# A change to a kernel

A Trainium2 kernel in raw Bass for eight cores. Each change is traced through the code before it is run; then its result is given, and at the end why.

## The inputs

The reference program's inputs, by name, type and shape, before any split over the cores:

~~~text
L0_attn_x: float32 [4, 1024, 256]
L0_attn_g_norm: float32 [256]
L0_attn_Wq: float32 [256, 2048]
L0_attn_Wkv: float32 [256, 256]
L0_attn_Wout: float32 [2048, 256]
L0_attn_g_out: float32 [256]
L0_ffn_w_gate: int8 [256, 1024]
L0_ffn_w_up: int8 [256, 1024]
L0_ffn_w_down: int8 [1024, 256]
L0_ffn_s_gate: float32 [1024]
L0_ffn_s_up: float32 [1024]
L0_ffn_s_down: float32 [256]
~~~

## The kernel

This version passes the check below. Parts that the changes do not touch are left out, as marked.

~~~python
import concourse.bass as bass
from concourse import mybir
from contextlib import ExitStack
CORES = 8
def bass_mqa_postln_swiglu_core(nc, x, g_norm, w_q, w_kv, w_out, g_out,
                                w_gate, w_up, w_down, s_gate, s_up, s_down, out):
    F32, F32R, I8 = mybir.dt.float32, mybir.dt.float32r, mybir.dt.int8
    ALU, ACT, AX = mybir.AluOpType, mybir.ActivationFunctionType, mybir.AxisListType
    w_gate, w_up, w_down = (w.bitcast(I8) for w in (w_gate, w_up, w_down))
    P = 128
    T, D = x.shape
    OWN = out.shape[0]
    DH = w_kv.shape[1] // 2
    H = w_q.shape[1] // DH
    INTER = w_gate.shape[1]
    assert DH == P and D == 2 * P and T == 2 * OWN
    C = D // P
    NT, HT = T // P, OWN // P
    W = 2 * OWN
    UH = NT // 2
    PAIRS = H // 2
    STEPS = 2 * UH
    UNITS = PAIRS * STEPS
    NB = 4
    AHEAD = 2
    KO = INTER // P
    NF = 4
    LAG = 4
    B = 32
    QUADS = P // B
    TURNED = 2 * PAIRS - 5
    LN_EPS, L2_EPS, SCALE = 1e-5, 1e-12, 16.0
    Q_EPS = L2_EPS / (SCALE * SCALE)
    PASSES = ((0, 1), (1, 0), (0, 0))
    SPLIT = 3
    WHOLE = H - SPLIT
    ITEMS = WHOLE + 2 * SPLIT
    LAST = UNITS - SPLIT * UH
    FULL = UNITS - 4
    HQ = OWN // 2
    PT = HT // 2
    HALVES = 2
    AT_Q, AT_DEN_ODD, AT_Y_ODD, AT_Y_EVEN = 0, 1, 2, 6
    AT_SCALE, AT_TURN, AT_MOVED, AT_QT = (1, 2), (1, 2), (4, 6), (4, 7)
# ... lines 45 to 48 left out
    with ExitStack() as top:
        def sem(name):
            return top.enter_context(nc.semaphore(name))
        def sb(name, shape, dt, where=None):
            return (where or top).enter_context(nc.sbuf_tensor(name, shape, dt))
        ps_s = [top.enter_context(nc.psum_tensor(f"ps_s{i}", [P, W], F32)) for i in range(2)]
        ps_aux = top.enter_context(nc.psum_tensor("ps_aux", [P, W], F32))
        ps_out = top.enter_context(nc.psum_tensor("ps_out", [P, W], F32))
        ident = sb("ident", [P, P], F32)
        half_neg = sb("half_neg", [P, NT], F32)
        ln_eps, k_eps, q_eps = (sb(f"{n}_eps", [P, NT], F32) for n in ("ln", "k", "q"))
# ... lines 60 to 67 left out
        k_sumsq = sb("k_sumsq", [P, NT], F32)
        k_sumsq_eps = sb("k_sumsq_eps", [P, NT], F32)
        k_rnorms = sb("k_rnorms", [P, NT], F32)
# ... lines 71 to 88 left out
        den_parts = sb("den_parts", [P, 2, QUADS, HT], F32)
        den_kept = [nc.dram_tensor(f"den_kept{i}", [P, QUADS * HT], F32).ap() for i in range(2)]
# ... lines 91 to 103 left out
            k32 = sb("k32", [P, NT, DH], F32, early)
            k_sq = sb("k_sq", [P, NT, DH], F32, early)
# ... lines 106 to 108 left out
        wd = sb("w_down", [P, KO, D], F32R)
# ... lines 110 to 117 left out
        h32 = [sb(f"h32_{i}", [P, HQ], F32) for i in range(NF)]
# ... lines 119 to 125 left out
        wkv_hi, wkv_lo, wq_hi, wq_lo, wo_hi, wo_lo = map(sem, ("wkv_hi", "wkv_lo", "wq_hi", "wq_lo", "wo_hi", "wo_lo"))
        x_stats, x_mv, x_eps, x_rstd, x_hat = map(sem, ("x_stats", "x_mv", "x_eps", "x_rstd", "x_hat"))
        xt_mm, xt_hi, xt_lo = map(sem, ("xt_mm", "xt_hi", "xt_lo"))
        kv_mm, k_squared, v_hi, v_lo, v_joined, k_sum, k_eps_added, k_rnorm, k_normed = map(
            sem, ("kv_mm", "k_squared", "v_hi", "v_lo", "v_joined", "k_sum", "k_eps_added", "k_rnorm", "k_normed"))
        kt_mm, kt_hi, kt_lo = map(sem, ("kt_mm", "kt_hi", "kt_lo"))
        q_mm, q_squared, q_copied, q_sum, q_eps_added, q_rnorm, q_normed = map(
            sem, ("q_mm", "q_squared", "q_copied", "q_sum", "q_eps_added", "q_rnorm", "q_normed"))
        qt_mm, qt_hi, qt_lo = map(sem, ("qt_mm", "qt_hi", "qt_lo"))
        q_scaled, q_turned = map(sem, ("q_scaled", "q_turned"))
        sum_added, p_turned, den_summed, den_stored, den_moved = map(
            sem, ("sum_added", "p_turned", "den_summed", "den_stored", "den_moved"))
        qt_moved = [sem(f"qt_moved{hd}") for hd in range(2)]
        MOVED = 16 * QUADS
        s_mm, p_done, p_lo_done, pv_mm = map(sem, ("s_mm", "p_done", "p_lo_done", "pv_mm"))
        half_done, half_folded = map(sem, ("half_done", "half_folded"))
        a_done, p_summed = map(sem, ("a_done", "p_summed"))
        den_mm, den_sum, den_inv, ot_hi, ot_lo, y_mm, y_added = map(
            sem, ("den_mm", "den_sum", "den_inv", "ot_hi", "ot_lo", "y_mm", "y_added"))
        post_step, post_mv, post_eps, post_rstd, x2_done = map(
            sem, ("post_step", "post_mv", "post_eps", "post_rstd", "x2_done"))
        f_cast, x2t_mm, x2t_hi, x2t_lo = map(sem, ("f_cast", "x2t_mm", "x2t_hi", "x2t_lo"))
        gu_mm, silu_done, h_done, h_hi, down_mm = map(sem, ("gu_mm", "silu_done", "h_done", "h_hi", "down_mm"))
        y_scaled, y_sum, y_mv, y_eps, y_rstd, y_done, y_stored = map(
            sem, ("y_scaled", "y_sum", "y_mv", "y_eps", "y_rstd", "y_done", "y_stored"))
        h_lo = [sem(f"h_lo{u}") for u in range(HALVES * KO)]
        y_stats = [sem(f"y_stats{t}") for t in range(HT)]
        CONSTS, F_DMAS, F_CASTS = 6, 6, 6
        AT_START, AT_X = 11, (2, 4)
        def item_of(n):
            if n < LAST:
                return n // UH, n % UH
            return WHOLE + (n - LAST) // 2, (n - LAST) % 2
        def columns(e):
            if e < WHOLE:
                return slice(0, OWN)
            g = (e - WHOLE) // SPLIT
            return slice(g * HQ, (g + 1) * HQ)
        def head(e):
            return e if e < WHOLE else WHOLE + (e - WHOLE) % SPLIT
        def tiles(e):
            return range(columns(e).start // P, columns(e).stop // P)
        def bank(e):
            c = columns(e)
            return slice((e % 2) * OWN + c.start, (e % 2) * OWN + c.stop)
        def units_done(e):
            return UH * (e + 1) if e < WHOLE else LAST + 2 * (e - WHOLE + 1)
        def den_ps(e):
            start = 0 if e < WHOLE else OWN
            return ps_aux[:, start:start + P * len(tiles(e))].rearrange("p (t n) -> p t n", n=P)
        def y_ps(e):
            return ps_aux if e < ITEMS - 1 else ps_out
        def half(i):
            return slice(i * HT, (i + 1) * HT)
        def keys(i):
            return slice(i * OWN, (i + 1) * OWN)
        def x_tiles(g):
            return (x_own, x_other)[g // 2][:, (g % 2) * PT:(g % 2 + 1) * PT, :]
        def x_cols(g):
            return slice(g * HQ, (g + 1) * HQ)
        def xt_ps(g):
            return (ps_s[0], ps_aux)[g // 2][:, (g % 2) * OWN:(g % 2 + 1) * OWN].rearrange("p (c t) -> p c t", c=C)
        def q_step(k, hd=1):
            return hd + 1 if k == 0 else k + 2
        def q_sums(of, k, hd):
            return of[:, :] if k else of[:, :].rearrange("p (t h) -> p h t", h=2)[:, hd]
        def adds(e):
            return 2 * min(e, 2 * (PAIRS - 2))
        def by_pe(k):
            return k in (0, PAIRS - 1)
        def pe_turns(k, hd):
            return hd + 1 if k == 0 else 2 + hd + 1
        def dma_turns(k):
            return k if k < PAIRS - 1 else PAIRS - 2
        def q_blocks(hd):
            return q32[:, :].rearrange("p (t h j b) -> p h j t b", h=2, t=HT, b=B)[:, hd]
        def turned(hd):
            return q_turns[:, hd, :].rearrange("p (j t b) -> p j t b", j=QUADS, t=HT)
        def moved(hd):
            return qT32[:, hd, :].rearrange("p (i t b) -> p t i b", i=QUADS, t=HT)
        def by_tile(of):
            return of.rearrange("p (t i b) -> p t i b", t=HT, i=QUADS)
        def q_units(of, k, hd):
            return (of[:, :].rearrange("p (n d) -> p n d", d=DH) if k else
                    of[:, :].rearrange("p (t h d) -> p h t d", h=2, d=DH)[:, hd])
        def down_out(t):
            return (ps_out, ps_aux)[t // PT][:, (t % PT) * OWN:(t % PT) * OWN + D]
        def x2t_ps(g):
            return (ps_s[1], ps_aux)[g][:, OWN:W].rearrange("p (c t) -> p c t", c=C)
        def gate_up_ps(u, m):
            start = (u % 2) * OWN + m * HQ
            return ps_s[(u // 2) % 2][:, start:start + HQ]
        def chunk(u):
            return divmod(u, KO)
        block = top.enter_context(nc.Block())
        @block.sync
        def _(sp):
# ... lines 223 to 240 left out
            def wq_load(k):
                sp.wait_ge(wq_lo, k - 1)
                sp.dma_start(wq_raw[k % 2][:, :, :], wq_v[k]).then_inc(wq_loaded[k % 2], 16)
            def wo_load(k):
                sp.wait_ge(wo_lo, k - 1)
                sp.dma_start(wo_raw[k % 2][:, :, :], wo_v[k]).then_inc(wo_loaded[k % 2], 16)
            def q_move(k, hd):
# ... lines 248 to 250 left out
                for i in range(QUADS):
                    sp.dma_start(qT32[:, hd, i * P:(i + 1) * P],
                                 q_turns[i * B:(i + 1) * B, hd, :].rearrange("a (j n) -> a j n", j=QUADS)).then_inc(qt_moved[hd], 16)
            def den_move(e):
                sp.wait_ge(den_summed, e + 1)
                if e >= 2:
                    sp.wait_ge(den_sum, e - 1)
                sp.dma_start(den_kept[e % 2], den_quads[:, e % 2, :]).then_inc(den_stored, 16)
                sp.wait_ge(den_stored, 16 * (e + 1))
                for i in range(QUADS):
                    sp.dma_start(den_parts[:, e % 2, i, :], den_kept[e % 2][i * B:(i + 1) * B, :].rearrange("a (j t) -> j a t", j=QUADS)).then_inc(den_moved, 16)
            wq_load(2)
            wo_load(2)
            wq_load(3)
            for k in range(PAIRS - 2):
                if k >= 1:
                    den_move(2 * k - 1)
# ... lines 268 to 279 left out
        def _(pool):
            nc.gpsimd.memset(ident[:, :], 0.0).then_inc(const_ready, 1)
            nc.gpsimd.memset(half_neg[:, :], -0.5).then_inc(const_ready, 1)
            for to, eps in ((ln_eps, LN_EPS), (k_eps, L2_EPS), (q_eps, Q_EPS)):
                nc.gpsimd.memset(to[:, :], eps).then_inc(const_ready, 1)
            pool.wait_ge(const_ready, CONSTS - 1)
            nc.gpsimd.affine_select(out=ident[:, :], in_=ident[:, :], compare_op=ALU.not_equal, fill=1.0,
                                    base=0, pattern=[[-1, P]], channel_multiplier=1).then_inc(const_ready, 1)
            def rsqrt(to, eps_to, of, eps, cols, ready, added, done, value):
                n = cols.stop - cols.start
                pool.wait_ge(ready, value)
                nc.gpsimd.tensor_tensor(eps_to[:, cols], of, eps[:, 0:n], ALU.add).then_inc(added, 1)
                pool.wait_ge(added, value)
                nc.gpsimd.tensor_tensor(to[:, cols], eps_to[:, cols], half_neg[:, 0:n], ALU.pow).then_inc(done, 1)
            def x_rstds(g):
                tiles_g = slice(g * PT, (g + 1) * PT)
                rsqrt(rstd, var_eps, mv[:, tiles_g, 1], ln_eps, tiles_g, x_mv, x_eps, x_rstd, g + 1)
            def k_rsqrt(i):
                rsqrt(k_rnorms, k_sumsq_eps, k_sumsq[:, half(i)], k_eps, half(i), k_sum, k_eps_added, k_rnorm, i + 1)
            def q_rsqrt(k, hd=1):
                pool.wait_ge(q_sum, q_step(k, hd))
                n = NT if k else HT
                nc.gpsimd.tensor_tensor(q_sums(sumsq_eps, k, hd), q_sums(sumsq, k, hd), q_eps[:, 0:n], ALU.add).then_inc(q_eps_added, 1)
                pool.wait_ge(q_eps_added, q_step(k, hd))
                nc.gpsimd.tensor_tensor(q_sums(rnorm, k, hd), q_sums(sumsq_eps, k, hd), half_neg[:, 0:n], ALU.pow).then_inc(q_rnorm, 1)
            def wq_split(k):
                pool.wait_ge(wq_hi, k + 1)
                nc.gpsimd.tensor_tensor(wq[k % 2][1][:, :, :], wq_raw[k % 2][:, :, :], wq[k % 2][0][:, :, :], ALU.subtract).then_inc(wq_lo, 1)
            for g in range(2):
                x_rstds(g)
            for g in range(2, NT // PT):
                x_rstds(g)
            q_rsqrt(0, 0)
            q_rsqrt(0, 1)
            k_rsqrt(0)
            pool.wait_ge(q_normed, 2)
            wq_split(1)
            k_rsqrt(1)
            def last_unit(e):
                pool.wait_ge(a_done, adds(e) + 2)
                pool.wait_ge(p_done, UH * (e + 1))
                nc.gpsimd.dma_start(sum_a[:, :], p32[UH - 1][:, :], accum_op=ALU.add).then_inc(sum_added, 16)
            for k in range(PAIRS - 1):
                q_rsqrt(k + 1)
                if k < PAIRS - 2:
                    last_unit(2 * k)
                    last_unit(2 * k + 1)
            def row_rstds(g, i):
                cols = slice(g * PT, (g + 1) * PT)
                rsqrt(rstd, var_eps, mv[:, cols, 1], ln_eps, cols, post_mv, post_eps, post_rstd, 2 * g + i + 1)
            for g in range(HALVES):
                for i in range(2):
                    row_rstds(g, i)
            for t in range(HT):
                rsqrt(rstd, var_eps, mv[:, t:t + 1, 1], ln_eps, slice(t, t + 1), y_mv, y_eps, y_rstd, t + 1)
        @block.scalar
        def _(act):
            def wq_split(k):
                act.wait_ge(wq_loaded[k % 2], 16 * (k // 2 + 1))
                if k >= 2:
                    act.wait_ge(q_mm, k - 1)
                act.activation(wq[k % 2][0][:, :, :], wq_raw[k % 2][:, :, :], ACT.Copy).then_inc(wq_hi, 1)
            def wo_split(k):
                act.wait_ge(wo_loaded[k % 2], 16 * (k // 2 + 1))
                if k >= 2:
                    act.wait_ge(y_mm, 2 * (k - 1))
                act.activation(wo[k % 2][0][:, :, :], wo_raw[k % 2][:, :, :], ACT.Copy).then_inc(wo_hi, 1)
            def cast(i):
                if i < 4:
                    to, of = wg[i // 2][:, i % 2, :], wi8[i // 2][:, i % 2, :]
                else:
                    to, of = (w[:, (i - 4) * (KO // 2):(i - 3) * (KO // 2), :] for w in (wd, wd8))
                act.activation(to, of, ACT.Copy).then_inc(f_cast, 1)
            def x_evac(g):
                act.wait_ge(xt_mm, g + 1)
                for c in range(C):
                    ins = act.activation(xnT[0][:, c, x_cols(g)], xt_ps(g)[:, c, :], ACT.Copy, scale=g_col[:, c:c + 1])
                ins.then_inc(xt_hi, 1)
            def kv_evac(i, ps):
                act.wait_ge(kv_mm, i + 1)
                kv = ps[:, :].rearrange("p (t n) -> p t n", n=2 * DH)
                act.activation(k_sq[:, half(i), :], kv[:, :, 0:DH], ACT.Square).then_inc(k_squared, 1)
                act.activation(v[0][:, half(i), :], kv[:, :, DH:2 * DH], ACT.Copy).then_inc(v_hi, 1)
            def kt_evac(i, ps):
                act.wait_ge(kt_mm, i + 1)
                act.activation(kT[0][:, keys(i)], ps, ACT.Copy).then_inc(kt_hi, 1)
            def q_evac(k, ps):
                act.wait_ge(q_mm, k + 1)
                if k >= 2:
                    act.wait_ge(q_turned, 2 * (k - 1))
                for hd in range(1 if k else 2):
                    act.activation(q_units(q_sq, k, hd), q_units(ps, k, hd), ACT.Square).then_inc(q_squared, 1)
                if by_pe(k):
                    act.activation(q32[:, :].rearrange("p (u a j) -> p u a j", a=B, j=QUADS),
                                   ps[:, :].rearrange("p (u j a) -> p u a j", a=B, j=QUADS), ACT.Copy).then_inc(q_copied, 1)
                else:
                    act.activation(q32[:, :], ps[:, :], ACT.Copy).then_inc(q_copied, 1)
            def q_scale(k, hd):
                act.wait_ge(q_rnorm, q_step(k))
# ... lines 379 to 383 left out
            def qt_moved_evac(k, hd):
                act.wait_ge(qt_moved[hd], MOVED * dma_turns(k))
                act.activation(by_tile(qT[k % 2][0][:, hd, :]), moved(hd), ACT.Copy).then_inc(qt_hi, 1)
            def qt_evac(k, hd, ps):
                act.wait_ge(qt_mm, pe_turns(k, hd))
                act.activation(qT[k % 2][0][:, hd, :], ps, ACT.Copy).then_inc(qt_hi, 1)
            def exps(n):
                act.wait_ge(s_mm, n + 1)
                if n >= NB:
                    act.wait_ge(pv_mm, n + 1 - NB)
                    e, j = item_of(n - NB)
                    if e < 2 * (PAIRS - 2) and j == UH - 1:
                        act.wait_ge(sum_added, 16 * (e + 1))
                    elif e < WHOLE:
                        act.wait_ge(a_done, adds(e) + max(j, 1))
                    else:
                        act.wait_ge(half_done, e - WHOLE + 1)
                if n >= FULL:
                    act.activation(p32[n % NB][:, :], ps_s[n % 2][:, :], ACT.Exp, scale=SCALE).then_inc(p_done, 1)
                    return
                act.activation(p32[n % NB][:, :], ps_s[n % 2][:, :], ACT.Exp, scale=SCALE)
                act.activation(p_hi[n % NB][:, :], ps_s[n % 2][:, :], ACT.Exp, scale=SCALE).then_inc(p_done, 1)
            def out_split(e):
                act.wait_ge(pv_mm, units_done(e))
                if e >= 2:
                    act.wait_ge(y_mm, e - 1)
                act.activation(oT[e % 2][0][:, columns(e)], ps_out[:, bank(e)], ACT.Copy).then_inc(ot_hi, 1)
            act.dma_start(g_col[:, :], g_norm.rearrange("(c p) -> p c", p=P), allow_slow_non_contiguous=True).then_inc(g_loaded, 16)
            wq_split(0)
            act.wait_ge(g_loaded, 16)
            x_evac(0)
            act.wait_ge(wkv_loaded, 16)
            act.activation(wkv[0][:, :, :], wkv_raw[:, :, :], ACT.Copy).then_inc(wkv_hi, 1)
            x_evac(1)
            q_evac(0, ps_s[1])
            x_evac(2)
            kv_evac(0, ps_out)
            qt_evac(0, 0, ps_s[0][:, 0:OWN])
            x_evac(3)
            wq_split(1)
            qt_evac(0, 1, ps_s[1][:, OWN:W])
            kt_evac(0, ps_s[1][:, 0:OWN])
            kv_evac(1, ps_aux)
            exps(0)
            kt_evac(1, ps_out[:, OWN:W])
            exps(1)
            wo_split(0)
            for k in range(PAIRS - 2):
                for s in range(STEPS):
                    n = STEPS * k + s + AHEAD
                    if s == 0 and k >= 1:
                        out_split(2 * k - 1)
                    if s == 0 and k + 2 < PAIRS:
# ... lines 437 to 473 left out
            def x2_evac(g):
                act.wait_ge(x2t_mm, g + 1)
                act.activation(x2T[0][:, :, g * HQ:(g + 1) * HQ], x2t_ps(g), ACT.Copy).then_inc(x2t_hi, 1)
            def hidden_hi(u):
                g, o = chunk(u)
                act.wait_ge(h_done, u + 1)
                act.activation(h[0][:, o, g * HQ:(g + 1) * HQ], h32[u % NF][:, :], ACT.Copy).then_inc(h_hi, 1)
            x2_evac(0)
            out_split(ITEMS - 1)
            for u in range(HALVES * KO):
                if u == KO:
                    x2_evac(1)
                    hidden_hi(u - 1)
                act.wait_ge(gu_mm, u + 1)
                if u >= NF:
                    act.wait_ge(h_done, u - NF + 1)
                act.activation(silu[u % NF][:, :], gate_up_ps(u, 0), ACT.Silu, scale=sg_col[:, u % KO:u % KO + 1]).then_inc(silu_done, 1)
                if u % KO:
                    hidden_hi(u - 1)
            hidden_hi(HALVES * KO - 1)
        @block.vector
        def _(dve):
            def x_norm(g):
                dve.wait_ge(x_loaded[g], 16)
                for t in range(PT):
                    ins = nc.vector.bn_stats(stats[:, g * PT + t, :], x_tiles(g)[:, t, :])
                ins.then_inc(x_stats, 1)
                dve.wait_ge(x_stats, g + 1)
                for t in range(g * PT, (g + 1) * PT):
                    ins = nc.vector.bn_aggr(mv[:, t, :], stats[:, t, :])
                ins.then_inc(x_mv, 1)
# ... lines 505 to 511 left out
            def x_split(g):
                dve.wait_ge(xt_hi, g + 1)
                for c in range(C):
                    ins = nc.vector.scalar_tensor_tensor(out=xnT[1][:, c, x_cols(g)], in0=xt_ps(g)[:, c, :],
                                                         scalar=g_col[:, c:c + 1], in1=xnT[0][:, c, x_cols(g)],
                                                         op0=ALU.mult, op1=ALU.subtract)
                ins.then_inc(xt_lo, 1)
            def k_norm_sum(i):
                dve.wait_ge(k_squared, i + 1)
                nc.vector.tensor_reduce(k_sumsq[:, half(i)], k_sq[:, half(i), :], AX.X, ALU.add).then_inc(k_sum, 1)
            def k_norm(i, ps):
                dve.wait_ge(k_rnorm, i + 1)
                dve.wait_ge(v_hi, i + 1)
                k = ps[:, :].rearrange("p (t s j a) -> p t s a j", s=2, j=QUADS, a=B)[:, :, 0]
                nc.vector.tensor_tensor(k32[:, half(i), :].rearrange("p t (a j) -> p t a j", j=QUADS), k,
                                        k_rnorms[:, half(i)].unsqueeze(2).unsqueeze(3).broadcast_to((P, HT, B, QUADS)), ALU.mult).then_inc(k_normed, 1)
            def v_split(i, ps):
                dve.wait_ge(v_hi, i + 1)
                kv = ps[:, :].rearrange("p (t n) -> p t n", n=2 * DH)
                nc.vector.tensor_tensor(v[1][:, half(i), :], kv[:, :, DH:2 * DH], v[0][:, half(i), :], ALU.subtract).then_inc(v_lo, 1)
            def v_join():
                dve.wait_ge(v_lo, 2)
                nc.vector.tensor_tensor(v32[:, :, :], v[0][:, :, :], v[1][:, :, :], ALU.add).then_inc(v_joined, 1)
            def kt_split(i, ps):
                dve.wait_ge(kt_hi, i + 1)
                nc.vector.tensor_tensor(kT[1][:, keys(i)], ps, kT[0][:, keys(i)], ALU.subtract).then_inc(kt_lo, 1)
            def q_norm_sum(k, hd=1):
                dve.wait_ge(q_squared, q_step(k, hd))
                if k >= 1:
                    dve.wait_ge(q_rnorm, q_step(k - 1))
                nc.vector.tensor_reduce(q_sums(sumsq, k, hd), q_units(q_sq, k, hd), AX.X, ALU.add).then_inc(q_sum, 1)
            def q_turn(k, hd):
                dve.wait_ge(q_scaled, 2 * (k - 1) + hd + 1)
                if k >= 2:
                    dve.wait_ge(qt_moved[hd], MOVED * (k - 1))
                nc.vector.transpose(turned(hd), q_blocks(hd)).then_inc(q_turned, 1)
            def qt_moved_split(k, hd):
                dve.wait_ge(qt_hi, 2 * k + hd + 1)
                nc.vector.tensor_tensor(by_tile(qT[k % 2][1][:, hd, :]), moved(hd), by_tile(qT[k % 2][0][:, hd, :]), ALU.subtract).then_inc(qt_lo, 1)
            def q_norm(k, hd=1):
                dve.wait_ge(q_rnorm, q_step(k, hd))
                dve.wait_ge(q_copied, k + 1)
                n = NT if k else HT
                nc.vector.tensor_tensor(q_units(q32, k, hd), q_units(q32, k, hd),
                                        q_sums(rnorm, k, hd).unsqueeze(2).broadcast_to((P, n, DH)), ALU.mult).then_inc(q_normed, 1)
            def qt_split(k, hd, ps):
                dve.wait_ge(qt_hi, 2 * k + hd + 1)
                nc.vector.tensor_tensor(qT[k % 2][1][:, hd, :], ps, qT[k % 2][0][:, hd, :], ALU.subtract).then_inc(qt_lo, 1)
            def p_split(n):
                dve.wait_ge(p_done, n + 1)
                if n >= NB:
                    dve.wait_ge(pv_mm, n + 1 - NB)
                nc.vector.tensor_tensor(p_lo[n % NB][:, :], p32[n % NB][:, :], p_hi[n % NB][:, :], ALU.subtract).then_inc(p_lo_done, 1)
            def sum_first_units(e):
                if e >= 1:
                    dve.wait_ge(p_summed, e)
                nc.vector.tensor_tensor(sum_a[:, :], p32[0][:, :], p32[1][:, :], ALU.add).then_inc(a_done, 1)
            def sum_unit(e, j):
                dve.wait_ge(a_done, adds(e) + j - 1)
                nc.vector.tensor_tensor(sum_a[:, :], sum_a[:, :], p32[j][:, :], ALU.add).then_inc(a_done, 1)
            def sum_fold(e):
                if e < 2 * (PAIRS - 2):
                    dve.wait_ge(sum_added, 16 * (e + 1))
                else:
                    dve.wait_ge(a_done, adds(e) + 3)
                if e >= TURNED + 2:
                    dve.wait_ge(den_mm, e - 1 - TURNED)
                elif e >= 2:
                    dve.wait_ge(p_turned, e - 1)
                nc.vector.tensor_tensor(p_sum[e % 2][:, :], sum_a[:, 0:OWN], sum_a[:, OWN:W], ALU.add).then_inc(p_summed, 1)
            def wq_split(k):
                dve.wait_ge(wq_hi, k + 1)
                nc.vector.tensor_tensor(wq[k % 2][1][:, :, :], wq_raw[k % 2][:, :, :], wq[k % 2][0][:, :, :], ALU.subtract).then_inc(wq_lo, 1)
            def wo_split(k):
                dve.wait_ge(wo_hi, k + 1)
                nc.vector.tensor_tensor(wo[k % 2][1][:, :, :], wo_raw[k % 2][:, :, :], wo[k % 2][0][:, :, :], ALU.subtract).then_inc(wo_lo, 1)
            def den_turn(e):
                dve.wait_ge(p_summed, e + 1)
                if e >= 1:
                    dve.wait_ge(den_summed, e)
                nc.vector.transpose(fold_b[:, :], p_sum[e % 2][:, :]).then_inc(p_turned, 1)
                dve.wait_ge(p_turned, e + 1)
                nc.vector.tensor_reduce(den_quads[:, e % 2, :].rearrange("p (j t) -> p t j", j=QUADS),
                                        fold_b[:, :].rearrange("p (t j b) -> p t j b", j=QUADS, b=B), AX.X, ALU.add).then_inc(den_summed, 1)
            def den_inverse(e):
                ts = tiles(e)
                if e < TURNED:
                    dve.wait_ge(den_moved, 16 * QUADS * (e + 1))
                    nc.vector.tensor_reduce(den[:, e % 2, :], den_parts[:, e % 2, :, :].rearrange("p i t -> p t i"), AX.X, ALU.add).then_inc(den_sum, 1)
                else:
                    dve.wait_ge(den_mm, e + 1 - TURNED)
                    nc.vector.tensor_reduce(den[:, e % 2, ts.start:ts.stop], den_ps(e), AX.X, ALU.add).then_inc(den_sum, 1)
                dve.wait_ge(den_sum, e + 1)
                nc.vector.reciprocal(rden[:, e % 2, ts.start:ts.stop], den[:, e % 2, ts.start:ts.stop]).then_inc(den_inv, 1)
            def out_split(e):
                dve.wait_ge(ot_hi, e + 1)
                nc.vector.tensor_tensor(oT[e % 2][1][:, columns(e)], ps_out[:, bank(e)], oT[e % 2][0][:, columns(e)], ALU.subtract).then_inc(ot_lo, 1)
            def y_tile(e, t):
# ... lines 610 to 613 left out
                return nc.vector.scalar_tensor_tensor(out=acc_y[:, t, :], in0=ps, scalar=r, in1=acc_y[:, t, :], op0=ALU.mult, op1=ALU.add)
            def y_add(e):
                dve.wait_ge(y_mm, e + 1)
                dve.wait_ge(den_inv, e + 1)
                if e >= 1:
                    dve.wait_ge(y_added, e)
                for t in tiles(e):
                    ins = y_tile(e, t)
                ins.then_inc(y_added, 1)
# ... lines 623 to 640 left out
            x_split(2)
            k_norm_sum(0)
            qt_split(0, 0, ps_s[0][:, 0:OWN])
            q_norm(0, 1)
            k_norm(0, ps_out)
            x_split(3)
            kt_split(0, ps_s[1][:, 0:OWN])
            v_split(0, ps_out)
            qt_split(0, 1, ps_s[1][:, OWN:W])
            k_norm_sum(1)
            k_norm(1, ps_aux)
            v_split(1, ps_aux)
            p_split(0)
            kt_split(1, ps_out[:, OWN:W])
            v_join()
            p_split(1)
            sum_first_units(0)
            wo_split(0)
            for k in range(PAIRS - 2):
                for s in range(STEPS):
                    n = STEPS * k + s + AHEAD
                    if s == 0:
                        if k >= 1:
                            out_split(2 * k - 1)
                        q_norm_sum(k + 1)
                    if s == 2 and k >= 1:
                        den_inverse(2 * k - 1)
                        y_add(2 * k - 1)
                    if s == UH:
                        out_split(2 * k)
                    if s == AT_QT[1]:
                        qt_moved_split(k + 1, 1)
                    if s == AT_Y_EVEN:
                        den_inverse(2 * k)
                        y_add(2 * k)
                    p_split(n)
                    if s in AT_TURN:
                        q_turn(k + 1, AT_TURN.index(s))
                    if s == AT_QT[0]:
                        qt_moved_split(k + 1, 0)
                    if s == 0:
                        if k >= 1:
                            den_turn(2 * k - 1)
                        sum_unit(2 * k, 2)
                    if s == UH - 1:
                        sum_fold(2 * k)
                        den_turn(2 * k)
                        sum_first_units(2 * k + 1)
                    if s == UH:
                        sum_unit(2 * k + 1, 2)
                    if s == STEPS - 1:
                        sum_fold(2 * k + 1)
                    if s == UH + 1:
                        if k + 2 < PAIRS:
# ... lines 695 to 709 left out
            def rows_stats(g, after):
                return rows_step(g, after, lambda t: nc.vector.bn_stats(stats[:, t, :], acc_y[:, t, :]))
# ... lines 712 to 734 left out
            def sum_half(e):
# ... lines 736 to 739 left out
                first = NB * (i % 2) // 2
                nc.vector.tensor_tensor(sum_b[:, :], p32[first][:, :], p32[first + 1][:, :], ALU.add).then_inc(half_done, 1)
            def fold_half(e):
                i = e - WHOLE
                dve.wait_ge(half_done, i + 1)
                dve.wait_ge(p_summed, e)
                nc.vector.tensor_tensor(fold_b[:, :], sum_b[:, 0:OWN], sum_b[:, OWN:W], ALU.add).then_inc(half_folded, 1)
                dve.wait_ge(half_folded, i + 1)
                dve.wait_ge(den_mm, e - 1 - TURNED)
                nc.vector.tensor_tensor(p_sum[e % 2][:, 0:HQ], fold_b[:, 0:HQ], fold_b[:, HQ:OWN], ALU.add).then_inc(p_summed, 1)
            k, n = PAIRS - 2, LAST - UH
            out_split(2 * k - 1)
# ... lines 752 to 809 left out
            def hidden(u):
                dve.wait_ge(silu_done, u + 1)
                if u >= NF:
                    dve.wait_ge(h_lo[u - NF], 1)
                nc.vector.scalar_tensor_tensor(out=h32[u % NF][:, :], in0=gate_up_ps(u, 1), scalar=su_col[:, u % KO:u % KO + 1],
                                               in1=silu[u % NF][:, :], op0=ALU.mult, op1=ALU.mult).then_inc(h_done, 1)
            def hidden_lo(u):
                g, o = chunk(u)
                dve.wait_ge(h_hi, u + 1)
                to = slice(g * HQ, (g + 1) * HQ)
                nc.vector.tensor_tensor(h[1][:, o, to], h32[u % NF][:, :], h[0][:, o, to], ALU.subtract).then_inc(h_lo[u], 1)
            dve.wait_ge(f_loaded, 16 * F_DMAS)
            den_inverse(ITEMS - 1)
# ... lines 823 to 846 left out
            def y_scale(t):
                dve.wait_ge(down_mm, t + 1)
                nc.vector.tensor_tensor(y[:, t, :], down_out(t), sd_b[:, :], ALU.mult).then_inc(y_scaled, 1)
            def y_residual(t):
                dve.wait_ge(y_scaled, t + 1)
                nc.vector.tensor_tensor(y[:, t, :], y[:, t, :], x2[:, t, :], ALU.add).then_inc(y_sum, 1)
            def y_moments(t):
                dve.wait_ge(y_sum, t + 1)
                nc.vector.bn_stats(stats[:, t, :], y[:, t, :]).then_inc(y_stats[t], 1)
                dve.wait_ge(y_stats[t], 1)
                nc.vector.bn_aggr(mv[:, t, :], stats[:, t, :]).then_inc(y_mv, 1)
            def y_norm(t):
                dve.wait_ge(y_rstd, t + 1)
                nc.vector.tensor_scalar(y[:, t, :], y[:, t, :], mv[:, t, 0:1], rstd[:, t:t + 1], ALU.subtract, ALU.mult).then_inc(y_done, 1)
            for u in range(KO, 2 * KO):
                hidden(u)
# ... lines 863 to 867 left out
                if u > KO:
                    hidden_lo(u - 1)
                if u == KO + 2:
                    y_scale(1)
                    y_residual(1)
                if u == KO + 3:
                    y_moments(1)
                if u in (KO + 4, KO + 5):
                    y_norm(u - KO - 4)
            hidden_lo(2 * KO - 1)
            for t in range(PT, HT):
                y_scale(t)
                y_residual(t)
                y_moments(t)
            for t in range(PT, HT):
                y_norm(t)
        @block.tensor
        def _(pe):
# ... lines 886 to 891 left out
            def kv_project(i, ps, ts):
                pe.wait_ge(wkv_lo, 1)
                for t in ts:
                    if t % PT == 0:
                        pe.wait_ge(xt_lo, (i * HT + t) // PT + 1)
                    for c in range(C):
                        for m, (a, w) in enumerate(PASSES):
                            ins = pe.matmul(ps[:, t * 2 * DH:(t + 1) * 2 * DH], xnT[a][:, c, (i * HT + t) * P:(i * HT + t + 1) * P],
                                            wkv[w][:, c, :], start=(c == 0 and m == 0), stop=(c == C - 1 and m == 2))
                if ts.stop == HT:
                    ins.then_inc(kv_mm, 1)
            def k_transpose(i, ps):
                pe.wait_ge(k_normed, i + 1)
                for t in range(HT):
                    ins = pe.transpose(ps[:, t * P:(t + 1) * P], k32[:, i * HT + t, :], ident[:, :])
                ins.then_inc(kt_mm, 1)
            def q_project(k, ps):
                pe.wait_ge(wq_lo, k + 1)
                for t in range(HT):
                    if k == 0 and t % PT == 0:
                        pe.wait_ge(xt_lo, t // PT + 1)
                    for c in range(C):
                        for m, (a, w) in enumerate(PASSES):
                            ins = pe.matmul(ps[:, t * 2 * DH:(t + 1) * 2 * DH], xnT[a][:, c, t * P:(t + 1) * P],
                                            wq[k % 2][w][:, c, :], start=(c == 0 and m == 0), stop=(c == C - 1 and m == 2))
                ins.then_inc(q_mm, 1)
            def q_transpose(k, hd, ps):
                pe.wait_ge(q_normed, hd + 1 if k == 0 else 3)
                for t in range(HT):
                    ins = pe.transpose(ps[:, t * P:(t + 1) * P], q32[:, (2 * t + hd) * DH:(2 * t + hd + 1) * DH], ident[:, :])
                ins.then_inc(qt_mm, 1)
            def scores(n):
                k, hd = divmod(head(item_of(n)[0]), 2)
                if n < LAST and n % UH == 0:
                    pe.wait_ge(qt_lo, n // UH + 1)
                if LAST <= n < LAST + 2 * SPLIT and n % 2 == 0:
                    pe.wait_ge(qt_lo, head(item_of(n)[0]) + 1)
                if n == 0:
                    pe.wait_ge(kt_lo, 1)
                if n == UH // 2:
                    pe.wait_ge(kt_lo, 2)
                if n >= 2:
                    pe.wait_ge(p_done, n - 1)
                q, per = columns(item_of(n)[0]), W // len(tiles(item_of(n)[0])) // P
                j0 = per * item_of(n)[1]
                for j in range(per):
                    for m, (a, w) in enumerate(PASSES):
                        ins = pe.matmul(ps_s[n % 2][:, j * (W // per):(j + 1) * (W // per)], kT[a][:, (j0 + j) * P:(j0 + j + 1) * P],
                                        qT[k % 2][w][:, hd, q], start=(m == 0), stop=(m == 2))
                ins.then_inc(s_mm, 1)
            def second(n):
# ... lines 943 to 950 left out
                if n in (0, UH // 2):
                    pe.wait_ge(v_lo, 1 if n == 0 else 2)
                if i == 0 and e >= 2:
                    pe.wait_ge(ot_lo, e - 1)
# ... lines 955 to 969 left out
            def project(e):
                pe.wait_ge(ot_lo, e + 1)
                k, hd = divmod(head(e), 2)
                pe.wait_ge(wo_lo, k + 1)
                if TURNED <= e < ITEMS - 1:
                    pe.wait_ge(den_inv, e + 1)
                for i, t in enumerate(tiles(e)):
                    for m, (a, w) in enumerate(PASSES):
                        ins = pe.matmul(y_ps(e)[:, i * D:(i + 1) * D], oT[e % 2][a][:, t * P:(t + 1) * P],
                                        wo[k % 2][w][:, hd, :], start=(m == 0), stop=(m == 2))
                ins.then_inc(y_mm, 1)
            def warm_up(count, ps, of):
                for n in range(count):
                    pe.matmul(ps, of[:, 0:P], of[:, 0:OWN], start=True, stop=True)
# ... lines 984 to 1004 left out
            for k in range(PAIRS - 2):
                for s in range(STEPS):
                    n = STEPS * k + s
                    if s == AT_Q:
                        if k >= 1:
                            pe.wait_ge(y_added, 2 * k - 1)
                        else:
                            pe.wait_ge(k_normed, 2)
                            pe.wait_ge(v_lo, 2)
                        q_project(k + 1, ps_aux)
                    scores(n + AHEAD)
                    if s == AT_Y_ODD and k >= 1:
                        pe.wait_ge(q_copied, k + 2)
                        project(2 * k - 1)
# ... lines 1019 to 1030 left out
            def gate_up(u):
                g, o = chunk(u)
                if o == 0:
                    pe.wait_ge(x2t_lo, g + 1)
                if u >= NF:
                    pe.wait_ge(h_done, u - NF + 1)
                for m in range(2):
                    for c in range(C):
                        for a in (1, 0):
                            ins = pe.matmul(gate_up_ps(u, m), wg[m][:, c, o * P:(o + 1) * P], x2T[a][:, c, g * HQ:(g + 1) * HQ],
                                            start=(c == 0 and a == 1), stop=(c == C - 1 and a == 0))
                ins.then_inc(gu_mm, 1)
            def down(u):
                g, o = chunk(u)
                pe.wait_ge(h_lo[u], 1)
                if u == 0:
                    pe.wait_ge(y_added, ITEMS)
                for t in range(g * PT, (g + 1) * PT):
                    for a in (1, 0):
                        ins = pe.matmul(down_out(t), h[a][:, o, t * P:(t + 1) * P], wd[:, o, :],
                                        start=(o == 0 and a == 1), stop=(o == KO - 1 and a == 0))
                    if o == KO - 1:
                        ins.then_inc(down_mm, 1)
            k, n = PAIRS - 2, LAST - UH
            pe.wait_ge(y_added, 2 * k - 1)
            q_project(k + 1, ps_aux)
            scores(n + 2)
            second(n)
# ... lines 1059 to 1113 left out
            for u in range(HALVES * KO):
# ... lines 1115 to 1120 left out
                if u == KO:
                    down(KO - 1)
                if u == 0:
                    denominators(ITEMS - 1)
                    project(ITEMS - 1)
                if u % KO >= LAG:
                    down(u - LAG)
            for u in range(2 * KO - LAG, 2 * KO):
                down(u)
_INS = ['L0_attn_x', 'L0_attn_g_norm', 'L0_attn_Wq', 'L0_attn_Wkv', 'L0_attn_Wout', 'L0_attn_g_out', 'L0_ffn_w_gate',
        'L0_ffn_w_up', 'L0_ffn_w_down', 'L0_ffn_s_gate', 'L0_ffn_s_up', 'L0_ffn_s_down']
def kernel(**inputs):
    import numpy as _np
    import concourse.bacc as _bacc
    from concourse import mybir as _mybir
    from concourse.bass_utils import run_bass_kernel_spmd as _run
    shared = {}
    for name in _INS[1:]:
        a = _np.ascontiguousarray(inputs[name])
        shared[f"in_{name}_dram"] = a.view(_np.int32) if a.dtype == _np.int8 else a
    x = _np.asarray(inputs['L0_attn_x'])
    batches, tokens, width = x.shape
    per = CORES // batches
    own = tokens // per
    in_maps = []
    for core in range(CORES):
        b, i = divmod(core, per)
        rows = _np.roll(x[b], -i * own, axis=0)
        in_maps.append({"in_L0_attn_x_dram": _np.ascontiguousarray(rows), **shared})
    nc = _bacc.Bacc("TRN2", target_bir_lowering=False, num_devices=1, dynamic_dma_scratch_size=1024)
    args = []
    for name in _INS:
        a = in_maps[0][f"in_{name}_dram"]
        args.append(nc.dram_tensor(f"in_{name}_dram", a.shape, _mybir.dt.from_np(a.dtype), kind="ExternalInput").ap())
    args.append(nc.dram_tensor("out_dram", (own, width), _mybir.dt.float32, kind="ExternalOutput").ap())
    bass_mqa_postln_swiglu_core(nc, *args)
    r = _run(nc, in_maps, core_ids=list(range(CORES)))
    out = _np.concatenate([r.results[core]["out_dram"] for core in range(CORES)], axis=0)
    return out.reshape(batches, tokens, width)
~~~

## The check

Each version is built for the chip and then run in the instruction-level simulator with its race detector on. The run must end, and the outputs must be finite and agree with the reference within bounds. A version can fail by a data race, a semaphore race, a deadlock, NaN or inf, wrong values, a read of memory that it has not written, or a refusal by the build. The simulator fills memory that was never written with NaN and refuses most reads of bytes that still belong to an earlier tile.

## Change 1, to the kernel above

~~~diff
--- before.py
+++ after.py
@@ -133,8 +133,8 @@
             sem, ("q_mm", "q_squared", "q_copied", "q_sum", "q_eps_added", "q_rnorm", "q_normed"))
         qt_mm, qt_hi, qt_lo = map(sem, ("qt_mm", "qt_hi", "qt_lo"))
         q_scaled, q_turned = map(sem, ("q_scaled", "q_turned"))
-        sum_added, p_turned, den_summed, den_stored, den_moved = map(
-            sem, ("sum_added", "p_turned", "den_summed", "den_stored", "den_moved"))
+        sum_added, p_turned, den_summed, den_stored = map(sem, ("sum_added", "p_turned", "den_summed", "den_stored"))
+        den_moved = [sem(f"den_moved{i}") for i in range(2)]
         qt_moved = [sem(f"qt_moved{hd}") for hd in range(2)]
         MOVED = 16 * QUADS
         s_mm, p_done, p_lo_done, pv_mm = map(sem, ("s_mm", "p_done", "p_lo_done", "pv_mm"))
@@ -151,7 +151,7 @@
         h_lo = [sem(f"h_lo{u}") for u in range(HALVES * KO)]
         y_stats = [sem(f"y_stats{t}") for t in range(HT)]
         CONSTS, F_DMAS, F_CASTS = 6, 6, 6
-        AT_START, AT_X = 11, (2, 4)
+        AT_START, AT_X = 11, (2, 0)
         def item_of(n):
             if n < LAST:
                 return n // UH, n % UH
@@ -177,6 +177,10 @@
             return ps_aux if e < ITEMS - 1 else ps_out
         def half(i):
             return slice(i * HT, (i + 1) * HT)
+        def part(j):
+            return slice(0, HT) if j == 0 else slice(HT + (j - 1) * PT, HT + j * PT)
+        def in_half(j):
+            return slice(part(j).start % HT, (part(j).stop - 1) % HT + 1)
         def keys(i):
             return slice(i * OWN, (i + 1) * OWN)
         def x_tiles(g):
@@ -258,7 +262,7 @@
                 sp.dma_start(den_kept[e % 2], den_quads[:, e % 2, :]).then_inc(den_stored, 16)
                 sp.wait_ge(den_stored, 16 * (e + 1))
                 for i in range(QUADS):
-                    sp.dma_start(den_parts[:, e % 2, i, :], den_kept[e % 2][i * B:(i + 1) * B, :].rearrange("a (j t) -> j a t", j=QUADS)).then_inc(den_moved, 16)
+                    sp.dma_start(den_parts[:, e % 2, i, :], den_kept[e % 2][i * B:(i + 1) * B, :].rearrange("a (j t) -> j a t", j=QUADS)).then_inc(den_moved[e % 2], 16)
             wq_load(2)
             wo_load(2)
             wq_load(3)
@@ -295,7 +299,7 @@
                 tiles_g = slice(g * PT, (g + 1) * PT)
                 rsqrt(rstd, var_eps, mv[:, tiles_g, 1], ln_eps, tiles_g, x_mv, x_eps, x_rstd, g + 1)
             def k_rsqrt(i):
-                rsqrt(k_rnorms, k_sumsq_eps, k_sumsq[:, half(i)], k_eps, half(i), k_sum, k_eps_added, k_rnorm, i + 1)
+                rsqrt(k_rnorms, k_sumsq_eps, k_sumsq[:, part(i)], k_eps, part(i), k_sum, k_eps_added, k_rnorm, i + 1)
             def q_rsqrt(k, hd=1):
                 pool.wait_ge(q_sum, q_step(k, hd))
                 n = NT if k else HT
@@ -315,6 +319,7 @@
             pool.wait_ge(q_normed, 2)
             wq_split(1)
             k_rsqrt(1)
+            k_rsqrt(2)
             def last_unit(e):
                 pool.wait_ge(a_done, adds(e) + 2)
                 pool.wait_ge(p_done, UH * (e + 1))
@@ -355,11 +360,11 @@
                 for c in range(C):
                     ins = act.activation(xnT[0][:, c, x_cols(g)], xt_ps(g)[:, c, :], ACT.Copy, scale=g_col[:, c:c + 1])
                 ins.then_inc(xt_hi, 1)
-            def kv_evac(i, ps):
-                act.wait_ge(kv_mm, i + 1)
-                kv = ps[:, :].rearrange("p (t n) -> p t n", n=2 * DH)
-                act.activation(k_sq[:, half(i), :], kv[:, :, 0:DH], ACT.Square).then_inc(k_squared, 1)
-                act.activation(v[0][:, half(i), :], kv[:, :, DH:2 * DH], ACT.Copy).then_inc(v_hi, 1)
+            def kv_evac(j, ps):
+                act.wait_ge(kv_mm, j + 1)
+                kv = ps[:, :].rearrange("p (t n) -> p t n", n=2 * DH)[:, in_half(j)]
+                act.activation(k_sq[:, part(j), :], kv[:, :, 0:DH], ACT.Square).then_inc(k_squared, 1)
+                act.activation(v[0][:, part(j), :], kv[:, :, DH:2 * DH], ACT.Copy).then_inc(v_hi, 1)
             def kt_evac(i, ps):
                 act.wait_ge(kt_mm, i + 1)
                 act.activation(kT[0][:, keys(i)], ps, ACT.Copy).then_inc(kt_hi, 1)
@@ -421,9 +426,10 @@
             qt_evac(0, 0, ps_s[0][:, 0:OWN])
             x_evac(3)
             wq_split(1)
+            kv_evac(1, ps_aux)
             qt_evac(0, 1, ps_s[1][:, OWN:W])
             kt_evac(0, ps_s[1][:, 0:OWN])
-            kv_evac(1, ps_aux)
+            kv_evac(2, ps_aux)
             exps(0)
             kt_evac(1, ps_out[:, OWN:W])
             exps(1)
@@ -490,7 +496,6 @@
                 act.activation(silu[u % NF][:, :], gate_up_ps(u, 0), ACT.Silu, scale=sg_col[:, u % KO:u % KO + 1]).then_inc(silu_done, 1)
                 if u % KO:
                     hidden_hi(u - 1)
-            hidden_hi(HALVES * KO - 1)
         @block.vector
         def _(dve):
             def x_norm(g):
@@ -518,15 +523,16 @@
                 ins.then_inc(xt_lo, 1)
             def k_norm_sum(i):
                 dve.wait_ge(k_squared, i + 1)
-                nc.vector.tensor_reduce(k_sumsq[:, half(i)], k_sq[:, half(i), :], AX.X, ALU.add).then_inc(k_sum, 1)
+                nc.vector.tensor_reduce(k_sumsq[:, part(i)], k_sq[:, part(i), :], AX.X, ALU.add).then_inc(k_sum, 1)
             def k_norm(i, ps):
                 dve.wait_ge(k_rnorm, i + 1)
                 dve.wait_ge(v_hi, i + 1)
-                k = ps[:, :].rearrange("p (t s j a) -> p t s a j", s=2, j=QUADS, a=B)[:, :, 0]
-                nc.vector.tensor_tensor(k32[:, half(i), :].rearrange("p t (a j) -> p t a j", j=QUADS), k,
-                                        k_rnorms[:, half(i)].unsqueeze(2).unsqueeze(3).broadcast_to((P, HT, B, QUADS)), ALU.mult).then_inc(k_normed, 1)
+                n = part(i).stop - part(i).start
+                k = ps[:, :].rearrange("p (t s j a) -> p t s a j", s=2, j=QUADS, a=B)[:, in_half(i), 0]
+                nc.vector.tensor_tensor(k32[:, part(i), :].rearrange("p t (a j) -> p t a j", j=QUADS), k,
+                                        k_rnorms[:, part(i)].unsqueeze(2).unsqueeze(3).broadcast_to((P, n, B, QUADS)), ALU.mult).then_inc(k_normed, 1)
             def v_split(i, ps):
-                dve.wait_ge(v_hi, i + 1)
+                dve.wait_ge(v_hi, 2 * i + 1)
                 kv = ps[:, :].rearrange("p (t n) -> p t n", n=2 * DH)
                 nc.vector.tensor_tensor(v[1][:, half(i), :], kv[:, :, DH:2 * DH], v[0][:, half(i), :], ALU.subtract).then_inc(v_lo, 1)
             def v_join():
@@ -596,7 +602,7 @@
             def den_inverse(e):
                 ts = tiles(e)
                 if e < TURNED:
-                    dve.wait_ge(den_moved, 16 * QUADS * (e + 1))
+                    dve.wait_ge(den_moved[e % 2], 16 * QUADS * (e // 2 + 1))
                     nc.vector.tensor_reduce(den[:, e % 2, :], den_parts[:, e % 2, :, :].rearrange("p i t -> p t i"), AX.X, ALU.add).then_inc(den_sum, 1)
                 else:
                     dve.wait_ge(den_mm, e + 1 - TURNED)
@@ -644,11 +650,13 @@
             q_norm(0, 1)
             k_norm(0, ps_out)
             x_split(3)
+            k_norm_sum(1)
             kt_split(0, ps_s[1][:, 0:OWN])
             v_split(0, ps_out)
             qt_split(0, 1, ps_s[1][:, OWN:W])
-            k_norm_sum(1)
             k_norm(1, ps_aux)
+            k_norm_sum(2)
+            k_norm(2, ps_aux)
             v_split(1, ps_aux)
             p_split(0)
             kt_split(1, ps_out[:, OWN:W])
@@ -663,17 +671,14 @@
                         if k >= 1:
                             out_split(2 * k - 1)
                         q_norm_sum(k + 1)
-                    if s == 2 and k >= 1:
-                        den_inverse(2 * k - 1)
-                        y_add(2 * k - 1)
                     if s == UH:
                         out_split(2 * k)
                     if s == AT_QT[1]:
                         qt_moved_split(k + 1, 1)
+                    p_split(n)
                     if s == AT_Y_EVEN:
                         den_inverse(2 * k)
                         y_add(2 * k)
-                    p_split(n)
                     if s in AT_TURN:
                         q_turn(k + 1, AT_TURN.index(s))
                     if s == AT_QT[0]:
@@ -685,6 +690,9 @@
                     if s == UH - 1:
                         sum_fold(2 * k)
                         den_turn(2 * k)
+                        if k >= 1:
+                            den_inverse(2 * k - 1)
+                            y_add(2 * k - 1)
                         sum_first_units(2 * k + 1)
                     if s == UH:
                         sum_unit(2 * k + 1, 2)
@@ -874,7 +882,6 @@
                     y_moments(1)
                 if u in (KO + 4, KO + 5):
                     y_norm(u - KO - 4)
-            hidden_lo(2 * KO - 1)
             for t in range(PT, HT):
                 y_scale(t)
                 y_residual(t)
@@ -898,10 +905,10 @@
                         for m, (a, w) in enumerate(PASSES):
                             ins = pe.matmul(ps[:, t * 2 * DH:(t + 1) * 2 * DH], xnT[a][:, c, (i * HT + t) * P:(i * HT + t + 1) * P],
                                             wkv[w][:, c, :], start=(c == 0 and m == 0), stop=(c == C - 1 and m == 2))
-                if ts.stop == HT:
+                if i == 1 or ts.stop == HT:
                     ins.then_inc(kv_mm, 1)
             def k_transpose(i, ps):
-                pe.wait_ge(k_normed, i + 1)
+                pe.wait_ge(k_normed, 2 * i + 1)
                 for t in range(HT):
                     ins = pe.transpose(ps[:, t * P:(t + 1) * P], k32[:, i * HT + t, :], ident[:, :])
                 ins.then_inc(kt_mm, 1)
@@ -1009,7 +1016,7 @@
                         if k >= 1:
                             pe.wait_ge(y_added, 2 * k - 1)
                         else:
-                            pe.wait_ge(k_normed, 2)
+                            pe.wait_ge(k_normed, 3)
                             pe.wait_ge(v_lo, 2)
                         q_project(k + 1, ps_aux)
                     scores(n + AHEAD)
@@ -1040,16 +1047,24 @@
                             ins = pe.matmul(gate_up_ps(u, m), wg[m][:, c, o * P:(o + 1) * P], x2T[a][:, c, g * HQ:(g + 1) * HQ],
                                             start=(c == 0 and a == 1), stop=(c == C - 1 and a == 0))
                 ins.then_inc(gu_mm, 1)
-            def down(u):
+            LAST_DOWN = (KO - 1, KO - 2)
+            def down(u, tiles_of=None):
                 g, o = chunk(u)
-                pe.wait_ge(h_lo[u], 1)
+                tiles_of = tiles_of or range(g * PT, (g + 1) * PT)
+                if u < 2 * KO - 1:
+                    pe.wait_ge(h_lo[u], 1)
+                else:
+                    pe.wait_ge(h_done, u + 1)
                 if u == 0:
                     pe.wait_ge(y_added, ITEMS)
-                for t in range(g * PT, (g + 1) * PT):
+                for t in tiles_of:
+                    if u == 2 * KO - 1:
+                        pe.matmul(down_out(t), h32[u % NF][:, (t - g * PT) * P:(t - g * PT + 1) * P], wd[:, o, :].bitcast(F32), start=False, stop=False)
+                        continue
                     for a in (1, 0):
                         ins = pe.matmul(down_out(t), h[a][:, o, t * P:(t + 1) * P], wd[:, o, :],
-                                        start=(o == 0 and a == 1), stop=(o == KO - 1 and a == 0))
-                    if o == KO - 1:
+                                        start=(o == 0 and a == 1), stop=(o == LAST_DOWN[g] and a == 0))
+                    if o == LAST_DOWN[g]:
                         ins.then_inc(down_mm, 1)
             k, n = PAIRS - 2, LAST - UH
             pe.wait_ge(y_added, 2 * k - 1)
@@ -1125,8 +1140,11 @@
                     project(ITEMS - 1)
                 if u % KO >= LAG:
                     down(u - LAG)
-            for u in range(2 * KO - LAG, 2 * KO):
+            for u in range(2 * KO - LAG, 2 * KO - 2):
                 down(u)
+            for t in range(PT, HT):
+                for u in (2 * KO - 1, 2 * KO - 2):
+                    down(u, range(t, t + 1))
 _INS = ['L0_attn_x', 'L0_attn_g_norm', 'L0_attn_Wq', 'L0_attn_Wkv', 'L0_attn_Wout', 'L0_attn_g_out', 'L0_ffn_w_gate',
         'L0_ffn_w_up', 'L0_ffn_w_down', 'L0_ffn_s_gate', 'L0_ffn_s_up', 'L0_ffn_s_down']
 def kernel(**inputs):
~~~

### Trace

**Step 1. Inventory, in diff order.**
- `den_moved` becomes two semaphores, one per `e % 2`. `AT_X` goes from `(2, 4)` to `(2, 0)`.
- `part(j)` and `in_half(j)` are new. `den_move` increments `den_moved[e % 2]`.
- Pool: `k_rsqrt` works by part, and a third call is added.
- ACT: `kv_evac` works by part (`ps_aux`, `k_sq`, `v[0]`). `kv_evac(1)` moves ahead of `qt_evac(0, 1)`, and `kv_evac(2)` follows `kt_evac(0)`. The final `hidden_hi` goes.
- DVE: `k_norm_sum` and `k_norm` work by part, `v_split` waits for `2 * i + 1`, and `den_inverse` waits on the parity semaphore. The prologue is reordered. `den_inverse(2k-1)` and `y_add(2k-1)` move from s=2 to s=UH-1. `p_split(n)` moves ahead of the s=6 block. The final `hidden_lo` goes.
- PE: `kv_mm` increments per call for i=1, and the `k_normed` thresholds change. `down` gains a tile range and an fp32 path for the last chunk; the closing loop is reordered.

**Step 2. Part arithmetic.** OWN=512 follows from `own = tokens // per` with 1024 tokens and `per` = 2: `ps_s` (two), `ps_aux` and `ps_out`, each `[P, 2*OWN]` fp32, then take 8 banks. Then HT=4, NT=8, PT=2, UH=4, STEPS=8. `part(0)`=0:4, `part(1)`=4:6, `part(2)`=6:8. `in_half` gives 0:4, then start 4%4=0 and stop 5%4+1=2, then 2:4. All 8 tiles are covered once. `k_norm` has n=4, 2, 2, so the broadcast shapes match. Pool reads `k_eps[:, 0:n]`, which has 8 columns.

**Step 3. Do the k counts meet?** `kv_evac(2)` waits for `kv_mm` 3. `kv_project(0, …)` gives one at `ts.stop == HT`; i=1 gives one per call. Those calls are in omitted lines. The `ts` parameter and the old stop test fit two calls of PT tiles, but this cannot be confirmed. With two calls, `k_squared`, `v_hi`, `k_sum`, `k_rnorm` and `k_normed` each reach 3. `k_transpose(0)` waits for 1 and `k_transpose(1)` for 3. `v_split(0)` waits for `v_hi` 1 and `v_split(1)` for 3. `q_project(1)` waits for `k_normed` 3 and `v_lo` 2. No stale threshold of 2 is printed.

**Step 4. Does splitting `ps_aux` create a bank conflict?** Tiles 0 and 1 occupy columns 0:512, bank 0; tiles 2 and 3 occupy bank 1. `kv_evac(1)` reads bank 0 while PE may write bank 1. `k_norm(1)` reads bank 0 after `dve.wait_ge(v_hi, i + 1)`=2, when ACT has left it; ACT's `kv_evac(2)` reads bank 1. `k_norm(2)` and `v_split(1)` both wait for `v_hi` 3. `x_split(3)` reads bank 1, and the tiles there wait for `xt_lo` 4. Distinct banks are safe under the Trainium skill's PSUM page.

**Step 5. Prologue cycle?** DVE now holds `kt_split(0)` behind `k_norm_sum(1)`, which needs `kv_evac(1)` and `kv_mm` 2. The first i=1 matmuls need `xt_lo` (4+0)//2+1=3, from `x_split(2)`, earlier on DVE. `q_transpose(0, 1)` needs `q_normed` 2 and `k_transpose(0)` needs `k_normed` 1; `q_norm(0, 1)` and `k_norm(0)` both precede. A cycle would require `scores(0)` to sit before the first i=1 projection on PE. That order is omitted. Old ACT order had `kv_evac(1)` before `exps(0)`, which favours projection first.

**Step 6. `k_transpose(1)` target.** `kt_evac(1)` reads `ps_out[:, OWN:W]`, old kv data for half 0. Its last DVE reader, `v_split(0)`, precedes `k_norm(2)`, and the PE wait is `k_normed` 3. Ordered.

**Step 7. Parity semaphores.** e=0 raises `den_moved[0]` to 64 and the wait is 64*(0+1). e=1 raises `den_moved[1]` to 64, wait 64. e=2 raises slot 0 to 128, wait 128. The largest e in the loop, 2*PAIRS-6, is below `TURNED`=2*PAIRS-5. Can e=2k increments mix with e=2k-1 now that its wait is late? Different semaphores. `den_move(e)` waits for `den_sum` e-1, so `den_inverse(e-2)` has consumed its wait and the parts slot before reuse. `den_kept` reuse is covered by the same wait.

**Step 8. Moved `den_inverse(2k-1)`, k=1.** At s=0 `den_turn(1)` writes quads slot 1. At s=3 `den_turn(2)` writes slot 0, whose old transfer was waited for by `den_inverse(0)` at s=6 of k=0. Then `den_inverse(1)` follows, with `den_sum` 2 in sequence. In the last trip, k=PAIRS-3, the same holds. For `den_turn(3)` at k=2, s=0, slot 1 was drained by `den_inverse(1)`. `fold_b` is protected by `den_summed`.

**Step 9. Is `ps_aux` overwritten before the late `y_add(2k-1)`?** `project(2k)` begins `pe.wait_ge(ot_lo, e + 1)`; that increment is `out_split(2k)` at DVE s=4, behind `y_add(2k-1)` at s=3. VectorE is strict FIFO by the Trainium skill's TensorE page. The next `q_project` waits for `y_added`. Whether the omitted PE lines hold another writer is not visible.

**Step 10. Deadlock from the move?** `y_add(2k-1)` needs `y_mm` 2k from `project(2k-1)` at PE s=1, fed by `out_split(2k-1)` at DVE s=0. `sum_first_units(2k+1)`, now behind it, is needed only by `exps(8k+8)`. `den_moved` needs `den_turn(2k-1)` at s=0. No cycle.

**Step 11. `p_split(8k+8)` ahead of `y_add(2k)` at s=6.** `scores(8k+8)` needs `qt_lo` 2k+3, from `qt_moved_split(k+1, 0)` at s=4. Its exp needs `a_done` from `sum_first_units` at s=3. PE needs `y_added` 2k+1 only at the next k, before `scores(8k+10)`. Closed.

**Step 12. `down`.** The main loop issues up to 2KO-5. The new loop issues 2KO-4 and 2KO-3. Then for t=2 and t=3 come 2KO-1 and 2KO-2. The last chunk reads `h32[u % NF]`, after `h_done` 2KO from `hidden(2*KO - 1)`; no later `hidden` reuses the slot. Columns are 0:128 and 128:256, equal to HQ. Both operands are fp32 in SBUF after the `wd` bitcast, and the cast wrote those bytes. One full fp32 product replaces hi plus lo.

**Step 13. Flags and leftovers.** `start=False` adds to the group opened at o=0. `LAST_DOWN[1]`=KO-2 gives the stop and `down_mm` increments 3 and 4; group 0 still gives 1 and 2. The two tiles lie in different `ps_aux` banks, so `y_scale(2)` may read bank 0 during tile 3. `h_lo[2KO-2]` still comes from `hidden_lo(u - 1)` at u=2KO-1, and ACT's `hidden_hi` likewise. Nobody printed waits for the removed increments.

**Step 14. `AT_X`.** Its uses are omitted, so its effect on ordering cannot be traced.

**Step 15. Weighing.** No fault follows from printed lines. The riskiest new access is the late `y_add(2k-1)` read of `ps_aux`, closed by `pe.wait_ge(ot_lo, e + 1)` in `project`. Remaining doubt lies in the omitted PE prologue and `AT_X`, with deadlock the likeliest alternative. The forecast is a pass.

Verdict before the run: it passes the check (chance of passing: 80 in 100).

### Result

The version passed the check. It also gave the right result on a Trainium2 chip.

## Why change 1 passed

A near version failed with a semaphore race:

~~~text
SemaphoreRace: SP (I-120) increments semaphore 156:den_moved from 128 to 144 and is not ordered after DVE (I-1270)'s wait for it >= 128, which can be met by SP (I-100) (incremented it to 80), SP (I-101) (incremented it to 96), SP (I-102) (incremented it to 112), SP (I-103) (incremented it to 128) and also by SP (I-101) (incremented it to 96), SP (I-102) (incremented it to 112), SP (I-103) (incremented it to 128) and this update: on hardware the wait may pass after either.
~~~

From that version to this one:

~~~diff
--- before.py
+++ after.py
@@ -134,6 +134,6 @@
         qt_mm, qt_hi, qt_lo = map(sem, ("qt_mm", "qt_hi", "qt_lo"))
         q_scaled, q_turned = map(sem, ("q_scaled", "q_turned"))
-        sum_added, p_turned, den_summed, den_stored, den_moved = map(
-            sem, ("sum_added", "p_turned", "den_summed", "den_stored", "den_moved"))
+        sum_added, p_turned, den_summed, den_stored = map(sem, ("sum_added", "p_turned", "den_summed", "den_stored"))
+        den_moved = [sem(f"den_moved{i}") for i in range(2)]
         qt_moved = [sem(f"qt_moved{hd}") for hd in range(2)]
         MOVED = 16 * QUADS
@@ -263,5 +263,5 @@
                 sp.wait_ge(den_stored, 16 * (e + 1))
                 for i in range(QUADS):
-                    sp.dma_start(den_parts[:, e % 2, i, :], den_kept[e % 2][i * B:(i + 1) * B, :].rearrange("a (j t) -> j a t", j=QUADS)).then_inc(den_moved, 16)
+                    sp.dma_start(den_parts[:, e % 2, i, :], den_kept[e % 2][i * B:(i + 1) * B, :].rearrange("a (j t) -> j a t", j=QUADS)).then_inc(den_moved[e % 2], 16)
             wq_load(2)
             wo_load(2)
@@ -603,5 +603,5 @@
                 ts = tiles(e)
                 if e < TURNED:
-                    dve.wait_ge(den_moved, 16 * QUADS * (e + 1))
+                    dve.wait_ge(den_moved[e % 2], 16 * QUADS * (e // 2 + 1))
                     nc.vector.tensor_reduce(den[:, e % 2, :], den_parts[:, e % 2, :, :].rearrange("p i t -> p t i"), AX.X, ALU.add).then_inc(den_sum, 1)
                 else:
~~~

The easiest place to break was the late `den_inverse(2 * k - 1)`. In trip k=1 it now follows `den_turn(2)`, which raises `den_summed` to 3. SP's `den_move(2)` also needs `den_sum` 1, already given by `den_inverse(0)`. Its DMAs may therefore run before DVE has waited for e=1.

With one `den_moved`, e=1 ends at 128 and the first DMA of e=2 makes 128 to 144. That is the message's pair: the wait for 128 could be met by e=1's four increments, or by three of them and the new one. The Trainium skill's DMA page gives the same rule: completions of a later DMA on a shared semaphore can fill the count before the earlier DMA has landed. Before the change, `den_inverse(1)` stood at s=2, ahead of `den_turn(2)` at s=3 on the same engine, so `den_summed` 3 came after the wait.

Here `.then_inc(den_moved[e % 2], 16)` sends e=2 to slot 0, while `dve.wait_ge(den_moved[e % 2], 16 * QUADS * (e // 2 + 1))` waits for 64 on slot 1. The next user of slot 1, e=3, is held by `sp.wait_ge(den_sum, e - 1)`, that is 2, which `den_inverse(1)` gives after its wait.

The trace in hindsight. The forecast was right. Step 7 decided it: separate semaphores for e=2k and e=2k-1, with the `den_sum` wait holding e+2 on the same slot. It did not work out that the moved call makes a single `den_moved` race.

Step 10 is false in "is needed only by `exps(8k+8)`". `exps(8k+9)` has j=1 and waits for the same `adds(e) + 1`, and so does `sum_unit(2k+1, 2)`. Step 10 also places `project(2k-1)` at PE s=1; `AT_Y_ODD` is 2, so it is issued at s=2, after `scores(8k+4)`. The absence of a cycle stands.

Steps 3, 5 and 14 rested on left-out lines: the i=1 `kv_project` calls, the PE prologue order and the uses of `AT_X`. Step 9 left open another writer of `ps_aux`. The result settles that these cause no failure.

To carry over. When a wait on DMA completions moves behind the instruction that releases the next transfer, check whether the next transfer's increments can reach the same semaphore before that wait without being ordered after the increments that it counts; if each slot has its own semaphore, check that some wait holds the slot's next user until the count is consumed or the counted increments have arrived.
